# A change to a kernel

A Trainium2 kernel in raw Bass. Each change is traced through the code before it is run; then its result is given, and at the end why.

## The inputs

From the reference program:

~~~python
kernel_name = 'mk_lm_tower_d1_tok_ids768_r4_78cf5c'
~~~

The reference program's inputs, by name, type and shape:

~~~text
x: int32 [8, 512]
L0_tok_quantum_params: float32 [8000, 3, 6, 2]
L0_tok_post_w: float32 [192, 6]
L0_tok_post_b: float32 [192]
L0_attn_W_qkv: float32 [192, 576]
L0_attn_b_qkv: float32 [576]
L0_ffn_Wg: float32 [192, 8]
L0_ffn_W1: float32 [8, 192, 384]
L0_ffn_b1: float32 [8, 384]
L0_ffn_W2: float32 [8, 384, 192]
L0_ffn_b2: float32 [8, 192]
~~~

## The kernel

This version passes the check below. Parts that the changes do not touch are left out, as marked.

~~~python
import itertools
import math
from contextlib import ExitStack
import numpy as np
import concourse.bass as bass
from concourse import mybir
ALU = mybir.AluOpType
ACT = mybir.ActivationFunctionType
AX = mybir.AxisListType
F32 = mybir.dt.float32
I32 = mybir.dt.int32
U32 = mybir.dt.uint32
BF16 = mybir.dt.bfloat16
QUBITS = 6
LAYERS = 3
ANGLES = LAYERS * QUBITS * 2
EPS = 1e-5
ROUNDER = 1.5 * 2.0 ** 23
TWO_PI_HIGH = 6.28125
TWO_PI_LOW = 2 * math.pi - TWO_PI_HIGH
PI_BELOW = 3.1415925
CHUNK_BATCHES = (4, 4)
def build(nc, token_ids, angles, emb_two, emb_raw, qkv_w, gate_w, up_w, down_w, out):
    P = 128
    TOKENS = token_ids.shape[0] * token_ids.shape[1]
    BATCHES, SEQ = token_ids.shape
    D = qkv_w.shape[1] // 3
    D1 = D - P
    K1 = D1 + 1
    TILES = SEQ // P
    T = TOKENS // P
    E = gate_w.shape[1]
    HID = up_w.shape[1] // E
    HC = HID // P
    SCALE = 1.0 / math.sqrt(D)
    REGION = TOKENS + P
    STEP = 4
    BLOCKS = 2 * TOKENS // P + E - 1
    STEPS = -(-BLOCKS // STEP)
    ROWS = E * REGION + 2 * STEP * P
    RING = 4
    RESULTS = 8
    CHUNKS = len(CHUNK_BATCHES)
    LAST = [sum(CHUNK_BATCHES[:c + 1]) for c in range(CHUNKS)]
    TILE0 = [(LAST[c] - CHUNK_BATCHES[c]) * TILES for c in range(CHUNKS)]
    COUNT = [n * TILES for n in CHUNK_BATCHES]
    CT = max(COUNT)
    LATE = [LAST[c] - 2 for c in range(CHUNKS - 1)]
    ANGLE_TILES = (16, 11, 5)
    ANGLE_LAST = [sum(ANGLE_TILES[:p + 1]) for p in range(len(ANGLE_TILES))]
    ANGLE_CHUNK = (0, 1, 1)
    GATHERS_EARLY = 4
    FEATURE_BATCHES = (1, 3, 1, 3)
    FEATURE_LAST = [sum(FEATURE_BATCHES[:p + 1]) for p in range(len(FEATURE_BATCHES))]
    USED = ANGLES - QUBITS
    F = P // TILES
    PU = QUBITS + 1
    UNIT = 2 * QUBITS + 3
    GATE = UNIT + 1
    SHARE, DEST = UNIT + 1, UNIT + 2
    SHIFT = QUBITS + 2
    routed = nc.dram_tensor("routed", (ROWS, F), F32, kind="Internal").ap()
    ids_view = token_ids.rearrange("b (p j) -> p b j", j=TILES)
    out_rows = out.rearrange("b s d -> (b s) d")
    out_view = out.rearrange("b (p j) d -> b p (j d)", j=TILES)
    ctx = ExitStack()
    with ctx:
        def sb(name, shape, dt=F32):
            return ctx.enter_context(nc.sbuf_tensor(name, shape, dt))
        def sem(name):
            return ctx.enter_context(nc.semaphore(name))
        ids = sb("ids", [P, BATCHES, TILES], I32)
        theta_all = sb("theta_all", [P, T, ANGLES])
        angle_stages = sb("angle_stages", [P, 3, CT, ANGLES])
# ... lines 75 to 78 left out
        def table(name, *dims):
            return sb(name, [P, int(np.prod(dims)) * CT]), dims
# ... lines 81 to 109 left out
        before = sb("before", [P, P], BF16)
# ... lines 111 to 214 left out
        bank_a = ctx.enter_context(nc.psum_tensor("bank_a", [P, TILES, 512], F32))
        bank_b = ctx.enter_context(nc.psum_tensor("bank_b", [P, 2, 512], F32))
        bank_c = ctx.enter_context(nc.psum_tensor("bank_c", [P, 512], F32))
        bank_d = ctx.enter_context(nc.psum_tensor("bank_d", [P, 512], F32))
# ... lines 219 to 262 left out
        keys_done = sem("keys_done")
        keys_copied = sem("keys_copied")
        wt_done = sem("wt_done")
        wt_copied = sem("wt_copied")
# ... lines 267 to 269 left out
        queries_done = sem("queries_done")
        queries_copied = sem("queries_copied")
        st_done = sem("st_done")
        exp_done = sem("exp_done")
# ... lines 274 to 312 left out
        def blocks_of(s):
            return range(s * STEP, min(s * STEP + STEP, BLOCKS))
        def part_of(b):
            return [b < n for n in FEATURE_LAST].index(True)
        def part_tiles(p):
            c = [FEATURE_LAST[p] <= n for n in LAST].index(True)
            first = (FEATURE_LAST[p] - FEATURE_BATCHES[p]) * TILES
            return c, first, FEATURE_LAST[p] * TILES
        def angle_tiles(p):
            return ANGLE_CHUNK[p], ANGLE_LAST[p] - ANGLE_TILES[p], ANGLE_LAST[p]
        def of(entry, n):
            tensor, dims = entry
            names = "abcd"[0:len(dims)]
            return tensor[:, 0:int(np.prod(dims)) * n].rearrange(
                f"p ({' '.join(names)} t) -> p {' '.join(names)} t", **dict(zip(names, dims)))
# ... lines 328 to 379 left out
        def _(pool):
# ... lines 381 to 391 left out
            def gather_angles(first, last):
                for t in range(first, last):
                    b, j = divmod(t, TILES)
                    p = [t < n for n in ANGLE_LAST].index(True)
                    pool.indirect_dma_start(out=theta_all[:, t, :], out_offset=None, in_=angles,
                                            in_offset=bass.IndirectOffsetOnAxis(ids[:, b, j:j + 1], 0)
                                            ).then_inc(angles_in[p], 16)
# ... lines 399 to 402 left out
            def pstep(instruction):
                psteps[0] += 1
                instruction.then_inc(pair_step, 1)
            def pjoin():
                pool.wait_ge(pair_step, psteps[0])
# ... lines 408 to 431 left out
                pool.tensor_tensor(la[:, 2, :, 1], d2[:, 5:6].to_broadcast(two), r[:, 1, 0:3:2], ALU.mult)
                pool.tensor_tensor(lt[:, 0], lr[:, 0], r[:, 5, 2], ALU.mult)
                pool.tensor_tensor(lt[:, 1:6:4], lr[:, 4:6], r[:, 5, 2:3].to_broadcast(two), ALU.mult)
                pool.tensor_tensor(lt[:, 2:7:4], lr[:, 1:3], lv[:, 1:2].to_broadcast(two), ALU.mult)
                pool.tensor_tensor(lt[:, 3], lr[:, 3], lv[:, 1], ALU.mult)
                pstep(pool.tensor_tensor(lt[:, 7], lr[:, 6], lv[:, 0], ALU.mult))
                pjoin()
                pool.tensor_tensor(lt[:, 1], lr[:, 8], lt[:, 1], ALU.subtract)
                pool.tensor_tensor(lt[:, 5], lr[:, 7], lt[:, 5], ALU.add)
                pool.tensor_tensor(la[:, 1], la[:, 1], la[:, 2], ALU.add)
                pstep(pool.tensor_tensor(lcx[:, 0], r[:, 0, 0:4].rearrange("p (x z) t -> p x z t", x=2).unsqueeze(2).to_broadcast(
                    [P, 2, 2, 2, n]), la[:, 0].unsqueeze(3).to_broadcast([P, 2, 2, 2, n]), ALU.mult))
                pjoin()
                pool.tensor_tensor(lcx[:, 1, :, :, 0], r[:, 0, 1:6:4].unsqueeze(2).to_broadcast(four), la[:, 1], ALU.mult)
                pstep(pool.tensor_tensor(lcx[:, 1, :, :, 1], r[:, 0, 0:3:2].unsqueeze(2).to_broadcast(four), la[:, 1], ALU.mult))
                pjoin()
                pstep(pool.tensor_tensor(lc[:, 0], lc[:, 0], lc[:, 1], ALU.add))
                pjoin()
                pstep(pool.tensor_tensor(lc[:, 0], lc[:, 0], lt, ALU.mult))
                pjoin()
                pstep(pool.tensor_tensor(lc[:, 0, 0:4], lc[:, 0, 0:4], lc[:, 0, 4:8], ALU.add))
                pjoin()
                pstep(pool.tensor_tensor(lc[:, 0, 0:2], lc[:, 0, 0:2], lc[:, 0, 2:4], ALU.add))
                pjoin()
                pool.tensor_tensor(of(x_exp, n)[:, 5], lc[:, 0, 0], lc[:, 0, 1], ALU.add).then_inc(last_done, 1)
            def pair_strings(c):
                n = COUNT[c]
                r, t = of(bloch, n), of(turn, n)
                b, e, d2 = of(pair_b, n), of(pair_e, n), of(last_2, n)
                odd, tl = of(parity, n), of(tails, n)
                h, v = of(first_h, n), of(first_w, n)
                lr, lt, lv = of(last_r, n), of(last_t, n), of(last_v, n)
                la = of(last_a, n).rearrange("p k (x m) t -> p k x m t", x=2)
                lc = of(last_c, n)
                lcx = lc.rearrange("p k (x m z) t -> p k x m z t", x=2, m=2)
                s, d, x = of(pair_s, n), of(pair_d, n), of(x_exp, n)
                two, four = [P, 2, n], [P, 2, 2, n]
                pool.wait_ge(ring_ready, 1)
                pool.tensor_tensor(b[:, 3, :, 0], r[:, 0, 2:4], r[:, 1, 2:4], ALU.mult)
                pool.tensor_copy(b[:, 0:3, 0, 0], r[:, 3:6, 2])
                pool.tensor_tensor(odd[:, 1:5:3, 1], r[:, 0:3:2, 1], r[:, 1:4:2, 1], ALU.mult)
                pool.tensor_copy(odd[:, 0, 1], r[:, 0, 1])
                pool.tensor_tensor(h[:, 0:2], r[:, 1, 1:2].to_broadcast(two), r[:, 0, 2:4], ALU.mult)
                pool.tensor_tensor(h[:, 2:4], r[:, 1, 2:3].to_broadcast(two), r[:, 0, 1:4:2], ALU.mult)
                pool.tensor_tensor(e[:, 0, 0], r[:, 0, 2], r[:, 2, 2], ALU.mult)
                pool.tensor_tensor(e[:, 0, 5], r[:, 0, 3], r[:, 1, 3], ALU.mult)
                pool.tensor_tensor(e[:, 1:5, 6], r[:, 1:5, 1], r[:, 2:6, 2], ALU.mult)
                pool.tensor_copy(e[:, 1:5, 8], r[:, 2:6, 1])
                pool.tensor_tensor(lr.rearrange("p (a b) t -> p a b t", a=3),
                                         t[:, 5].unsqueeze(2).to_broadcast([P, 3, 3, n]),
                                         t[:, 0].unsqueeze(1).to_broadcast([P, 3, 3, n]), ALU.mult)
# ... lines 483 to 520 left out
                pjoin()
                pool.tensor_tensor(b[:, :, :, 1], r[:, 2:6, 1].unsqueeze(2).to_broadcast([P, 4, 2, n]), b[:, :, :, 0],
                                         ALU.mult)
                pool.tensor_tensor(e[:, 1:5, 6], e[:, 1:5, 6], b[:, :, 1, 0], ALU.mult)
                pool.tensor_tensor(lcx[:, 1, :, :, 0], r[:, 0, 1:6:4].unsqueeze(2).to_broadcast(four), la[:, 1], ALU.mult)
                pstep(pool.tensor_tensor(lcx[:, 1, :, :, 1], r[:, 0, 0:3:2].unsqueeze(2).to_broadcast(four), la[:, 1], ALU.mult))
                pjoin()
                for z in range(2):
                    pool.tensor_tensor(e[:, 1:5, 3 * z:3 * z + 3], r[:, 1:5, 2 + z].unsqueeze(2).to_broadcast(
                        [P, 4, 3, n]), b[:, :, z], ALU.mult)
                pstep(pool.tensor_tensor(lc[:, 0], lc[:, 0], lc[:, 1], ALU.add))
                pjoin()
                g = e.rearrange("p q (g b) t -> p q g b t", g=3)
                pool.tensor_tensor(g, g, t[:, 1:6].unsqueeze(2).to_broadcast([P, 5, 3, 3, n]), ALU.mult)
                pstep(pool.tensor_tensor(lc[:, 0], lc[:, 0], lt, ALU.mult))
                pjoin()
                pool.tensor_tensor(s, g[:, :, 0:2, 1], g[:, :, 0:2, 2], ALU.subtract)
                pool.tensor_tensor(d[:, :, 2], g[:, :, 2, 0], g[:, :, 2, 1], ALU.add)
                pstep(pool.tensor_tensor(lc[:, 0, 0:4], lc[:, 0, 0:4], lc[:, 0, 4:8], ALU.add))
                pjoin()
                pool.tensor_tensor(d[:, :, 0], g[:, :, 0, 0], s[:, :, 1], ALU.add)
                pool.tensor_tensor(d[:, :, 1], g[:, :, 1, 0], s[:, :, 0], ALU.subtract)
                pool.tensor_tensor(d[:, :, 2], d[:, :, 2], g[:, :, 2, 2], ALU.add)
                pstep(pool.tensor_tensor(lc[:, 0, 0:2], lc[:, 0, 0:2], lc[:, 0, 2:4], ALU.add))
                pjoin()
                pool.tensor_tensor(d, d, t[:, 0:5], ALU.mult)
                pstep(pool.tensor_tensor(x[:, 5], lc[:, 0, 0], lc[:, 0, 1], ALU.add))
                pjoin()
                pstep(pool.tensor_tensor(x[:, 0:5], d[:, :, 0], d[:, :, 1], ALU.add))
                pjoin()
                pstep(pool.tensor_tensor(x[:, 0:5], x[:, 0:5], d[:, :, 2], ALU.add))
                pjoin()
                pool.tensor_tensor(x, x, sin_of(c, 2, 0), ALU.mult).then_inc(pairs_done, 1)
            def rstd1(p):
                c, first, last = part_tiles(p)
                own = slice(first - TILE0[c], last - TILE0[c])
                pool.wait_ge(var1_done, c + 1)
                pool.tensor_tensor(rs1[:, own], ve1[:, own], minus_half[:, own], ALU.pow).then_inc(rs1_done, 1)
            def rstd2(b):
                pool.wait_ge(var2_done, b + 1)
                pool.tensor_tensor(rs2[:, :], ve2[:, :], minus_half[:, 0:TILES], ALU.pow).then_inc(rs2_done, 1)
            def scatter(b, k):
                pool.wait_ge(slot_done, b + 1)
                pool.wait_ge(gates_done, b + 1)
                hold(pool)
                for j in range(TILES):
                    pool.indirect_dma_start(
                        out=routed, out_offset=bass.IndirectOffsetOnAxis(slot[:, b, k, j:j + 1], 0),
                        in_=rows[:, b, k, j, :], in_offset=None).then_inc(scattered, 16)
            def constants():
                step(pool.iota(blk_i[:, :], [[1, BLOCKS]], base=0, channel_multiplier=0))
                step(pool.iota(exp_i[:, :], [[1, E]], base=0, channel_multiplier=0))
                pool.wait_ge(ones_done, 1)
                step(pool.affine_select(out=before_f[:, :], in_=ones[:, :], compare_op=ALU.is_gt, fill=0.0, base=0,
                                        pattern=[[1, P]], channel_multiplier=-1))
                pool.wait_ge(rows_clear, 1)
                step(pool.memset(rows[:, :, :, :, UNIT:UNIT + 1], 1.0))
                for k in range(2):
                    step(pool.iota(rows[:, :, k, :, DEST].bitcast(I32), [[SEQ, BATCHES], [1, TILES]], base=0,
                                   channel_multiplier=TILES))
                join()
                step(pool.tensor_copy(blk[:, :], blk_i[:, :]))
                step(pool.tensor_copy(exp_f[:, :], exp_i[:, :]))
                step(pool.tensor_copy(before[:, :], before_f[:, :]))
                join()
                pool.sem_inc(const_done, 1)
            gather_angles(COUNT[0], COUNT[0] + GATHERS_EARLY)
            join()
            constants()
            last_string(0)
            gather_angles(COUNT[0] + GATHERS_EARLY, ANGLE_LAST[1])
            rstd1(0)
            rstd1(1)
            gather_angles(ANGLE_LAST[1], T)
            pair_strings(1)
            rstd2(0)
            pool.wait_ge(pads_out, 16 * (E + 1))
            for b in range(BATCHES):
                scatter(b, 0)
                if b == 0:
                    rstd1(2)
                    rstd1(3)
                if b + 1 < BATCHES:
                    rstd2(b + 1)
                scatter(b, 1)
            pool.wait_ge(h2_out, 16 * BATCHES)
            pool.wait_ge(order_done, 1)
            for m in range(BLOCKS):
                last_shared = pool.value_load(t_i[0:1, 1, m:m + 1], min_val=1, max_val=BLOCKS + 1)
                pool.wait_ge(y_done, m + 1)
                pool.wait_ge(landed, last_shared)
                hold(pool)
                pool.indirect_dma_start(
                    out=out_rows, out_offset=bass.IndirectOffsetOnAxis(
                        xb[:, m // STEP % RING, m % STEP, DEST:DEST + 1].bitcast(I32), 0),
                    in_=y[:, m % RESULTS, :], in_offset=None, bounds_check=TOKENS - 1,
                    oob_is_err=False, compute_op=ALU.add).then_inc(added[m % RESULTS], 16)
        @block.vector
        def _(dve):
            steps = [0]
            def step(instruction):
# ... lines 622 to 659 left out
            def reduce_angles(p):
                c, first, last = angle_tiles(p)
                theta = theta_all[:, first:last, 0:USED]
                count, near, fold = [a[:, first - TILE0[c]:last - TILE0[c], 0:USED] for a in (turns, turned, folded)]
                dve.wait_ge(angles_in[p], 16 * (last - first))
                cstep(dve.tensor_scalar(count, theta, 1 / (2 * math.pi), ROUNDER, ALU.mult, ALU.add))
                cjoin()
                cstep(dve.tensor_scalar(count, count, ROUNDER, None, ALU.subtract))
                cjoin()
                cstep(dve.scalar_tensor_tensor(theta, count, -TWO_PI_HIGH, theta, ALU.mult, ALU.add))
                cjoin()
                cstep(dve.scalar_tensor_tensor(theta, count, -TWO_PI_LOW, theta, ALU.mult, ALU.add))
                cjoin()
                dve.tensor_scalar(near, theta, PI_BELOW, -PI_BELOW, ALU.min, ALU.max).then_inc(reduced, 1)
                dve.wait_ge(reduced, p + 1)
                dve.scalar_tensor_tensor(fold, near, -1.0, near, ALU.mult, ALU.max).then_inc(folded_done, 1)
# ... lines 676 to 680 left out
            def rotations(c):
                n = COUNT[c]
                r, t = of(bloch, n), of(turn, n)
                both_rows = [P, QUBITS, 2, n]
                if c > 0 and n != COUNT[c - 1]:
                    set_constants(n)
                dve.wait_ge(trig_done, 2 * len([p for p in ANGLE_CHUNK if p <= c]))
# ... lines 688 to 866 left out
            def chain_link(c, k):
                cjoin()
                chain_products(c, k)
                cjoin()
                chain_sum(c, k)
# ... lines 872 to 896 left out
            def both_ends(c):
                n = COUNT[c]
                cjoin()
                dve.wait_ge(pairs_done, 1)
                dve.tensor_tensor(ev[:, TILE0[c]:TILE0[c] + n, 0:QUBITS].rearrange("p t q -> p q t"), of(z_exp, n),
                                  of(x_exp, n), ALU.subtract).then_inc(ev_done, 1)
# ... lines 903 to 966 left out
            def variance1(c):
# ... lines 968 to 977 left out
                form(c, 0, E)
            def features(p):
                c, first, last = part_tiles(p)
                n = last - first
                tiles = slice(first, last)
                own = slice(first - TILE0[c], last - TILE0[c])
                scale = rs1[:, own].unsqueeze(2)
                dve.wait_ge(rs1_done, p + 1)
                dve.tensor_tensor(u[:, tiles, 0:PU], ev[:, tiles, 0:PU], scale.to_broadcast([P, n, PU]), ALU.mult
                                  ).then_inc(u_done, 1)
                step(dve.tensor_tensor(form_s[:, own, 0], form_s[:, own, 0], scale.to_broadcast([P, n, E]), ALU.mult))
                join()
                dve.tensor_tensor(w[:, tiles, 0:E], form_s[:, own, 0], form_w[:, 0, :, PU].unsqueeze(1).to_broadcast([P, n, E]),
                                  ALU.add).then_inc(w_done, 1)
            def row_max(b, h):
                dve.wait_ge(s_done, 2 * b + h + 1)
                dve.tensor_reduce(nmax[:, b % 2, 2 * h:2 * h + 2], bank_a[:, 0:2, :], AX.X, ALU.max, negate=True
                                  ).then_inc(max_done, 1)
            def spread_max(b):
                dve.wait_ge(max_done, 2 * b + 2)
                if b >= 2:
                    dve.wait_ge(queries_done, b - 1)
                dve.tensor_copy(w_rep[:, b % 2, :, :, SHIFT],
                                nmax[:, b % 2, :].unsqueeze(2).to_broadcast([P, TILES, TILES])).then_inc(w_rep_done, 1)
            def context(b):
                dve.wait_ge(pv_done, b + 1)
                pu = bank_c[:, 0:P].rearrange("p (j f) -> p j f", f=F)[:, :, 0:E]
                step(dve.reciprocal(rinv[:, :], pu[:, :, PU]))
                join()
                dve.tensor_tensor(ev[:, b * TILES:(b + 1) * TILES, PU:UNIT], pu,
                                  rinv[:, :].unsqueeze(2).to_broadcast([P, TILES, E]), ALU.mult).then_inc(pu_done, 1)
            def shares(b):
                dve.wait_ge(gap_exp, b + 1)
                step(dve.tensor_scalar(gap_1[:, :], gap_e[:, :], 1.0, None, ALU.add))
                join()
                step(dve.reciprocal(rows[:, b, 0, :, SHARE], gap_1[:, :]))
                join()
                step(dve.tensor_tensor(rows[:, b, 1, :, SHARE], rows[:, b, 0, :, SHARE], gap_e[:, :], ALU.mult))
                join()
                step(dve.tensor_tensor(shared[:, :, :, :], mask[:, b % 2],
                                       rows[:, b, :, :, SHARE:SHARE + 1].to_broadcast([P, 2, TILES, E]), ALU.mult))
                join()
                dve.tensor_tensor(ev[:, b * TILES:(b + 1) * TILES, GATE:GATE + E], shared[:, 0], shared[:, 1], ALU.add
                                  ).then_inc(gates_done, 1)
            def slots(b):
                dve.wait_ge(rank_done, b + 1)
                rank = bank_c[:, P:P + TILES * E].rearrange("p (j e) -> p j e", e=E)
                dve.tensor_tensor(slot_e[:, :, :, :], mask[:, b % 2],
                                  rank.unsqueeze(1).to_broadcast([P, 2, TILES, E]), ALU.mult).then_inc(rank_read, 1)
                dve.wait_ge(rank_read, b + 1)
                step(dve.tensor_reduce(slot_r[:, :, :], slot_e[:, :, :, :], AX.X, ALU.add))
                join()
                dve.scalar_tensor_tensor(slot[:, b], choice[:, b % 2], float(REGION), slot_r[:, :, :],
                                         ALU.mult, ALU.add).then_inc(slot_done, 1)
# ... lines 1032 to 1042 left out
            def route(b):
# ... lines 1044 to 1053 left out
                step(dve.tensor_tensor(
                    mask[:, b % 2], choice[:, b % 2].unsqueeze(3).to_broadcast([P, 2, TILES, E]),
                    exp_f[:, :].unsqueeze(1).unsqueeze(1).to_broadcast([P, 2, TILES, E]), ALU.is_equal))
                join()
                step(dve.tensor_tensor(both[:, b, 0:TILES, :], mask[:, b % 2, 0], mask[:, b % 2, 1], ALU.add))
                join()
                with nc.allow_low_precision(reason="whole numbers up to 32 are exact in bfloat16"):
                    dve.tensor_reduce(both[:, b + 1, TILES, :], both[:, b].rearrange("p j e -> p e j"), AX.X, ALU.add
                                      ).then_inc(mask_done, 1)
            def normed(b):
                dve.wait_ge(rs2_done, b + 1)
                dve.tensor_tensor(gap_2[:, :], gap[:, :], rs2[:, :], ALU.mult).then_inc(gap_done, 1)
                step(dve.tensor_tensor(
                    rows[:, b, :, :, 0:UNIT], ev[:, b * TILES:(b + 1) * TILES, 0:UNIT].unsqueeze(1).to_broadcast(
                        [P, 2, TILES, UNIT]),
                    rs2[:, :].unsqueeze(1).unsqueeze(3).to_broadcast([P, 2, TILES, UNIT]), ALU.mult))
            for part in circuit_parts[1:5]:
                part(0)
            expectations(0)
            weights()
            variance1(0)
            features(0)
            features(1)
            reduce_angles(1)
            for i in range(-2, BATCHES + 2):
                late = i in LATE
                if i == 2:
                    dve.wait_ge(const_done, 1)
                if i >= 2:
                    variance2(i - 2)
                    route(i - 2)
                if i - 1 in LATE:
                    row_max(i + 1, 0)
                    features(3)
                if 1 <= i <= BATCHES:
                    context(i - 1)
                if 0 <= i + 1 < BATCHES:
                    row_max(i + 1, 1)
                    spread_max(i + 1)
                if i == 0:
                    rotations(1)
                    chain_start(1)
                if i == 1:
                    chain_link(1, 3)
                    chain_link(1, 4)
                if i == 2:
                    normed(0)
                if i >= 2:
                    slots(i - 2)
                if i == 2:
                    shares(0)
                if i + 2 < BATCHES and not late:
                    row_max(i + 2, 0)
                if i == -1:
                    reduce_angles(2)
                if i == 0:
                    chain_link(1, 1)
                    chain_link(1, 2)
                if i == 1:
                    chain_ends(1)
                if late:
                    both_ends(1)
                    variance1(1)
                    features(2)
                if i > 2:
                    normed(i - 2)
                    shares(i - 2)
            dve.wait_ge(count_done, 1)
            step(dve.tensor_scalar(count_i[:, 0:2], bank_a[:, 0, 0:2 * E].rearrange("p (h e) -> p h e", h=2), float(P - 1),
                                   None, ALU.add))
            step(dve.tensor_copy(count_i[:, 2], bank_a[:, 0, E:2 * E]))
            join()
            step(dve.tensor_scalar(nblk_i[:, :, :], count_i[:, :, :], 7, None, ALU.arith_shift_right))
            join()
            step(dve.tensor_copy(nblk[:, :, :], nblk_i[:, :, :]))
            step(dve.tensor_copy(cum[:, 0, :], nblk_i[:, 0, :]))
            join()
            step(dve.tensor_scalar(skip[:, :], nblk[:, 0, :], -float(P), float(REGION), ALU.mult, ALU.add))
            c = 0
            for shift in (1, 2, 4):
                step(dve.tensor_copy(cum[:, 1 - c, 0:shift], cum[:, c, 0:shift]))
                step(dve.tensor_tensor(cum[:, 1 - c, shift:E], cum[:, c, shift:E], cum[:, c, 0:E - shift], ALU.add))
                join()
                c = 1 - c
            step(dve.tensor_tensor(ge[:, :, :], blk[:, :].unsqueeze(1).to_broadcast([P, E, BLOCKS]),
                                   cum[:, c, :].unsqueeze(2).to_broadcast([P, E, BLOCKS]), ALU.is_ge))
            step(dve.tensor_tensor(first_late[:, :], cum[:, c, 0:E - 1], nblk[:, 2, 1:E], ALU.add))
            join()
            past = ge[:, 0:E - 1, :]
            step(dve.tensor_reduce(t_exp[:, :], past.rearrange("p e m -> p m e"), AX.X, ALU.add))
# ... lines 1144 to 1196 left out
            for m in range(BLOCKS):
                weighted(m)
                if m % STEP == 1 and m // STEP + 2 < STEPS:
                    expert_of(m // STEP + 2)
        @block.scalar
        def _(act):
            def trig(p):
                c, first, last = angle_tiles(p)
                own = slice(first - TILE0[c], last - TILE0[c])
                act.wait_ge(reduced, p + 1)
                act.activation(sine[:, c % 2, :, own], turned[:, own, 0:USED].rearrange("p t f -> p f t"), ACT.Sin
                               ).then_inc(trig_done, 1)
                act.wait_ge(folded_done, p + 1)
                act.activation(cosine[:, c % 2, :, own], folded[:, own, 0:USED].rearrange("p t f -> p f t"), ACT.Sin,
                               bias=half_pi[:, 0:1], scale=-1.0).then_inc(trig_done, 1)
            def up_copy():
                act.wait_ge(up_done, 1)
                act.copy(up_all[:, :], bank_a[:, 0, 0:HID]).then_inc(up_copied, 1)
            def keys_copy(b):
                act.wait_ge(keys_done, b + 1)
                act.copy(keys_t[:, b % 3, :], bank_d[:, :]).then_inc(keys_copied, 1)
            def wt_copy(b):
                act.wait_ge(wt_done, b + 1)
                act.copy(wt[:, b % 2, :], bank_a[:, 3, 0:P]).then_inc(wt_copied, 1)
            def queries_copy(b):
                act.wait_ge(queries_done, b + 1)
                act.copy(queries_t[:, :], bank_d[:, :]).then_inc(queries_copied, 1)
            def at_copy(b):
                act.wait_ge(at_done, b + 1)
                act.copy(at[:, :], bank_a[:, 2, 0:P]).then_inc(at_copied, 1)
            def a2t_copy(b):
                act.wait_ge(a2t_done, b + 1)
                act.copy(a2t[:, :], bank_a[:, 3, 0:P]).then_inc(a2t_copied, 1)
            def softmax(b, h):
                act.wait_ge(st_done, 2 * b + h + 1)
                if b > 0:
                    act.wait_ge(context_done, b)
                act.activation(prob[:, 2 * h:2 * h + 2, :], bank_b[:, :, :], ACT.Exp).then_inc(exp_done, 1)
            def context_copy(b):
                act.wait_ge(context_done, b + 1)
                act.copy(context_t[:, :], bank_c[:, 0:P]).then_inc(context_copied, 1)
            def h2_copy(b, h):
                act.wait_ge(h2_done, 2 * b + h + 1)
                act.copy(hres[:, b, 2 * h * D:2 * (h + 1) * D].rearrange("p (n d) -> p n d", n=2),
                         bank_a[:, 2:4, 0:D]).then_inc(h2_copied, 1)
            def spread_u(b):
                act.wait_ge(u_done, part_of(b) + 1)
                if b >= 2:
                    act.wait_ge(keys_done, b - 1)
                act.copy(u_rep[:, b % 2, :, :, 0:SHIFT + 1],
                         u[:, b * TILES:(b + 1) * TILES, 0:SHIFT + 1].unsqueeze(2).to_broadcast(
                             [P, TILES, TILES, SHIFT + 1])).then_inc(u_spread, 1)
            def spread_w(b):
                act.wait_ge(w_done, part_of(b) + 1)
                if b >= 2:
                    act.wait_ge(queries_done, b - 1)
                act.copy(w_rep[:, b % 2, :, :, 0:E],
                         w[:, b * TILES:(b + 1) * TILES, 0:E].unsqueeze(2).to_broadcast([P, TILES, TILES, E])
                         ).then_inc(w_spread, 1)
            def gap_exponent(b):
                act.wait_ge(gap_done, b + 1)
                if b > 0:
                    act.wait_ge(gates_done, b)
                act.activation(gap_e[:, :], gap_2[:, :], ACT.Exp).then_inc(gap_exp, 1)
            act.wait_ge(dve_step, 1)
            act.activation(gelu_ahead[:, :], half_pi[:, 0:1], ACT.Sin)
            trig(0)
            up_copy()
            spread_u(0)
            for i in range(-2, BATCHES + 4):
                late = i in LATE
                if 0 <= i < BATCHES:
                    queries_copy(i)
                if 1 <= i <= BATCHES:
                    context_copy(i - 1)
                if 4 <= i:
                    h2_copy(i - 4, 0)
                if -2 < i < BATCHES - 2 and not late:
                    spread_u(i + 2)
                if 0 <= i + 1 < BATCHES:
                    spread_w(i + 1)
                if i == 0:
                    trig(2)
                if 0 <= i < BATCHES:
                    softmax(i, 0)
                if 4 <= i:
                    h2_copy(i - 4, 1)
                if i + 2 < BATCHES and not late:
                    wt_copy(i + 2)
                    keys_copy(i + 2)
                if i == -2:
                    trig(1)
                if 1 <= i <= BATCHES:
                    at_copy(i - 1)
                if i == 2:
                    gap_exponent(0)
                if 0 <= i < BATCHES:
                    softmax(i, 1)
                if 2 < i < BATCHES + 2:
                    gap_exponent(i - 2)
                if 3 <= i < BATCHES + 3:
                    a2t_copy(i - 3)
                if late:
                    wt_copy(i + 2)
                    spread_u(i + 2)
                    keys_copy(i + 2)
            act.activation(gelu_ahead[:, :], half_pi[:, 0:1], ACT.Gelu)
            def gelu(m):
                s, n = divmod(m, STEP)
                act.wait_ge(hid_done, s + 1)
                if m >= STEP:
                    act.wait_ge(y_mm, m - STEP + 1)
                act.activation(hid[:, n, :], bank_a[:, n, 0:HID], ACT.Gelu).then_inc(gelu_done, 1)
            def xt_copy(s):
                act.wait_ge(xt_done, s + 1)
                if s > 0:
                    act.wait_ge(hid_done, s)
                act.copy(xt[:, 0, :], bank_d[:, 0:P]).then_inc(xt_copied, 1)
            def up_now_copy(s):
                act.wait_ge(picked, s + 1)
                if s >= 2:
                    act.wait_ge(hid_done, s - 1)
                act.copy(up_now[:, s % 2, :], bank_c[:, 0:HID]).then_inc(up_now_copied, 1)
            act.wait_ge(table_done, 1)
            first_rows = [act.value_load(t_i[0:1, 0, m:m + 1], min_val=0, max_val=ROWS - P)
                          for m in range(1, STEP, 2)]
            up_now_copy(0)
            act.wait_ge(scattered, 16 * 2 * T)
            for m, row in zip(range(1, STEP, 2), first_rows):
                act.dma_start(xb[:, 0, m, :], routed[bass.ds(row, P), :]).then_inc(block_in[0], 16)
            up_now_copy(1)
            xt_copy(0)
            for m in range(BLOCKS):
                s, n = divmod(m, STEP)
                gelu(m)
                if n == 1 and s + 1 < STEPS:
                    xt_copy(s + 1)
                if n == STEP - 1 and s + 2 < STEPS:
                    up_now_copy(s + 2)
        @block.tensor
        def _(pe):
# ... lines 1338 to 1352 left out
            pe.matmul(bank_a[:, 3, 0:E], lt1[0:D1, 0, :], lt1[0:D1, 0, 0:E], start=False, stop=True
                      ).then_inc(lifted_done, 1)
            pe.wait_ge(lifted_copied, 1)
            pe.matmul(bank_b[:, 0, 0:P], lqk0[:, 0, :], lqk0[:, 1, :], start=True, stop=False)
            pe.matmul(bank_b[:, 0, 0:P], lqk1[:, 0, :], lqk1[:, 1, :], start=False, stop=True).then_inc(score_done, 1)
            pe.wait_ge(m2_centered, 1)
            pe.transpose(bank_c[:, 0:P], m2c[:, 0:P], ident[:, :])
            pe.transpose(bank_c[0:K1, P:2 * P], m2c[:, P:D + 1], ident[:, :]).then_inc(m2t_done, 1)
            pe.wait_ge(m2t_copied, 1)
            pe.matmul(bank_d[:, 0:GATE], mt0[:, :], mt0[:, 0:GATE], start=True, stop=False)
            pe.matmul(bank_d[:, 0:GATE], mt1[0:D1, :], mt1[0:D1, 0:GATE], start=False, stop=True)
            pe.matmul(bank_d[:, GATE:GATE + E], mt0[:, :], wg0[:, :], start=True, stop=False)
            pe.matmul(bank_d[:, GATE:GATE + E], mt1[0:D1, :], wg1[:, :], start=False, stop=True).then_inc(gram_done, 1)
            pe.wait_ge(score_spread, 2)
            pe.wait_ge(ones_done, 1)
            pe.matmul(bank_b[:, 1, 0:2 * E * E], ones[0:F, :], form_d[:, :, :, :].rearrange("p a b f -> p (a b f)"), start=True, stop=True).then_inc(score_rep, 1)
            pe.wait_ge(up_in, 32)
            for e in range(E):
                pe.matmul(bank_a[:, 0, 0:HID], spread0[:, e, :], up0[:, e, :], start=(e == 0), stop=False)
                mm = pe.matmul(bank_a[:, 0, 0:HID], spread1[:, e, :], up1[0:K1, e, :], start=False, stop=(e == E - 1))
            mm.then_inc(up_done, 1)
            def flat(tensor, b):
                return tensor[:, b * TILES:(b + 1) * TILES, :].rearrange("p j f -> p (j f)")
            def keys(b):
                pe.wait_ge(u_spread, b + 1)
                if b == 1:
                    pe.wait_ge(keys_copied, 1)
                if b >= 2:
                    pe.wait_ge(queries_copied, b - 1)
                for j in range(TILES):
                    mm = pe.transpose(bank_d[:, j * P:(j + 1) * P],
                                      u_rep[:, b % 2, j, :, :].rearrange("p g f -> p (g f)"), ident[:, :])
                mm.then_inc(keys_done, 1)
            def factor(b):
                pe.wait_ge(w_done, part_of(b) + 1)
                if b > 0:
                    pe.wait_ge(wt_copied, b)
                if b >= 6:
                    pe.wait_ge(h2_copied, 2 * (b - 5))
                pe.transpose(bank_a[:, 3, 0:P], flat(w, b), ident[:, :]).then_inc(wt_done, 1)
            def queries(b):
                pe.wait_ge(w_spread, b + 1)
                pe.wait_ge(w_rep_done, b + 1)
                pe.wait_ge(keys_copied, min(b + 2, BATCHES))
                for j in range(TILES):
                    mm = pe.transpose(bank_d[:, j * P:(j + 1) * P],
                                      w_rep[:, b % 2, j, :, :].rearrange("p g f -> p (g f)"), ident[:, :])
                mm.then_inc(queries_done, 1)
            def both_scores(bt, bs, h):
                if 0 <= bt < BATCHES:
                    pe.wait_ge(queries_copied, bt + 1)
                    if 2 * bt + h > 0:
                        pe.wait_ge(exp_done, 2 * bt + h)
                if 0 <= bs < BATCHES:
                    pe.wait_ge(keys_copied, bs + 1)
                    pe.wait_ge(wt_copied, bs + 1)
                    if bs == 0:
                        pe.wait_ge(up_copied, 1)
                    if 2 * bs + 1 - h > 0:
                        pe.wait_ge(max_done, 2 * bs + 1 - h)
                for n in range(2):
                    if 0 <= bt < BATCHES:
                        k = 2 * h + n
                        r = slice(k * F, (k + 1) * F)
                        mm = pe.matmul(bank_b[:, n, :], keys_t[r, bt % 3, k * P:(k + 1) * P], queries_t[r, :],
                                       start=True, stop=True)
                        if n == 1:
                            mm.then_inc(st_done, 1)
                    if 0 <= bs < BATCHES:
                        j = 2 * (1 - h) + n
                        r = slice(j * F, (j + 1) * F)
                        mm = pe.matmul(bank_a[:, n, :], wt[r, bs % 2, :], keys_t[r, bs % 3, :], start=True, stop=True)
                        if n == 1:
                            mm.then_inc(s_done, 1)
            def context(b):
                pe.wait_ge(exp_done, 2 * b + 2)
                if b > 0:
                    pe.wait_ge(pu_done, b)
                if b >= 2:
                    pe.wait_ge(rank_read, b - 1)
                for k in range(TILES):
                    for j in range(TILES):
                        mm = pe.matmul(bank_c[j * F:(j + 1) * F, 0:P], u[:, b * TILES + k, :],
                                       prob[:, k, j * P:(j + 1) * P], start=(k == 0), stop=(k == TILES - 1),
                                       skip_group_check=True)
                mm.then_inc(context_done, 1)
            def merged(b):
                pe.wait_ge(context_copied, b + 1)
                pe.transpose(bank_c[:, 0:P], context_t[:, :], ident[:, :]).then_inc(pv_done, 1)
            def a_transpose(b):
                pe.wait_ge(pu_done, b + 1)
                if b > 0:
                    pe.wait_ge(t2_copied, b)
                if b >= 3:
                    pe.wait_ge(h2_copied, 2 * (b - 2))
                pe.transpose(bank_a[:, 2, 0:P], flat(ev, b), ident[:, :]).then_inc(at_done, 1)
            def gram(b):
                pe.wait_ge(at_copied, b + 1)
                pe.matmul(bank_a[:, 2, 2 * P:2 * P + TILES * (GATE + E)], at[:, :],
                          var2_w[:, :, :].rearrange("p j f -> p (j f)"), start=True, stop=True).then_inc(t2_done, 1)
            def ranks(b):
                pe.wait_ge(const_done, 1)
                pe.wait_ge(mask_done, b + 1)
                pe.wait_ge(t2_copied, b + 1)
                pe.wait_ge(pu_done, min(b + 2, BATCHES))
                at_col = P
                pe.matmul(bank_c[:, at_col:at_col + TILES * E], before[:, :],
                          both[:, b, 0:TILES, :].rearrange("p j e -> p (j e)"), start=True, stop=False, skip_group_check=True)
                pe.matmul(bank_c[:, at_col:at_col + TILES * E], ones_b[:, :],
                          both[:, b, TILES:TILES + 1, :].to_broadcast([P, TILES, E]), start=False, stop=False,
                          skip_group_check=True)
                for j in range(1, TILES):
                    mm = pe.matmul(bank_c[:, at_col + j * E:at_col + TILES * E], ones_b[:, :],
                                   both[:, b, 0:TILES - j, :].rearrange("p j e -> p (j e)"), start=False,
                                   stop=(j == TILES - 1), skip_group_check=True)
                mm.then_inc(rank_done, 1)
            def a2_transpose(b):
                pe.wait_ge(gates_done, b + 1)
                pe.wait_ge(wt_copied, min(b + 6, BATCHES))
                if b > 0:
                    pe.wait_ge(h2_copied, 2 * b)
                pe.transpose(bank_a[:, 3, 0:P], flat(ev, b), ident[:, :]).then_inc(a2t_done, 1)
            def residual(b, h):
                pe.wait_ge(a2t_copied, b + 1)
                pe.wait_ge(t2_copied, min(b + 3, BATCHES))
                pe.wait_ge(wt_copied, min(b + 6, BATCHES))
                if 2 * b + h > 0:
                    pe.wait_ge(h2_copied, 2 * b + h)
                for n in range(2):
                    r = slice((2 * h + n) * F, (2 * h + n + 1) * F)
                    mm = pe.matmul(bank_a[:, 2 + n, 0:D], a2t[r, :], m2[r, :], start=True, stop=True)
                mm.then_inc(h2_done, 1)
            pe.wait_ge(weights_done, 3)
            for i in range(-2, BATCHES + 4):
                late = i in LATE
                if 0 <= i < BATCHES:
                    queries(i)
                if 1 <= i <= BATCHES:
                    context(i - 1)
                if 4 <= i:
                    residual(i - 4, 0)
                both_scores(i, i + 1, 0)
                if 4 <= i:
                    residual(i - 4, 1)
                if 1 <= i <= BATCHES:
                    merged(i - 1)
                if i + 2 < BATCHES and not late:
                    factor(i + 2)
                    keys(i + 2)
                if 1 <= i <= BATCHES:
                    a_transpose(i - 1)
                if 2 <= i < BATCHES + 2:
                    ranks(i - 2)
                both_scores(i, BATCHES if late else i + 2, 1)
                if 1 <= i <= BATCHES:
                    gram(i - 1)
                if 3 <= i < BATCHES + 3:
                    a2_transpose(i - 3)
                if late:
                    factor(i + 2)
                    keys(i + 2)
                    both_scores(BATCHES, i + 2, 1)
            pe.matmul(bank_a[:, 0, 0:E], ones_b[:, :], both[:, BATCHES, TILES, :], start=True, stop=True)
            pe.matmul(bank_a[:, 0, E:2 * E], ones_b[:, :], both[:, BATCHES // 2, TILES, :], start=True, stop=True
                      ).then_inc(count_done, 1)
            def block_transpose(s):
                pe.wait_ge(block_in[s % RING], 16 * (STEP * (s // RING) + len(blocks_of(s))))
                if s > 0:
                    pe.wait_ge(xt_copied, s)
                pe.transpose(bank_d[:, 0:P], xb[:, s % RING, :, :].rearrange("p n f -> p (n f)"), ident[:, :]
                             ).then_inc(xt_done, 1)
            def pick_up(s):
                pe.wait_ge(pick_done, s + 1)
                if s > 0:
                    pe.wait_ge(up_now_copied, s)
                pe.matmul(bank_c[:, 0:HID], pick[:, s % 2].rearrange("p n f -> p (n f)"), up_all[:, :],
                          start=True, stop=True).then_inc(picked, 1)
            def up_proj(s):
                pe.wait_ge(xt_copied, s + 1)
                if s > 0:
                    pe.wait_ge(gelu_done, s * STEP)
                pe.wait_ge(up_now_copied, s + 1)
                for c in range(HC):
                    for n in range(len(blocks_of(s))):
                        r = slice(n * F, (n + 1) * F)
                        mm = pe.matmul(bank_a[:, n, c * P:(c + 1) * P], up_now[r, s % 2, c * P:(c + 1) * P], xt[r, 0, :],
                                       start=True, stop=True)
                mm.then_inc(hid_done, 1)
# ... lines 1541 to 1558 left out
            for m in range(BLOCKS):
                s, n = divmod(m, STEP)
                down_proj(m)
                if n == 0 and s + 1 < STEPS:
                    block_transpose(s + 1)
                if n == 1 and s + 1 < STEPS:
                    up_proj(s + 1)
                if n == 2 and s + 2 < STEPS:
                    pick_up(s + 2)
def kernel(x, L0_tok_quantum_params, L0_tok_post_w, L0_tok_post_b, L0_attn_W_qkv, L0_attn_b_qkv, L0_ffn_Wg,
# ... lines 1569 to 1603 left out
    for name in arrays:
        arrays[name] = np.ascontiguousarray(arrays[name])
        aps.append(nc.dram_tensor(name, arrays[name].shape, mybir.dt.from_np(arrays[name].dtype),
                                  kind="ExternalInput").ap())
    out = nc.dram_tensor("out", (x.shape[0], x.shape[1], embed), F32, kind="ExternalOutput").ap()
# ... lines 1609 to 1612 left out
~~~

## The check

Each version is built for the chip and then run in the instruction-level simulator with its race detector on. The run must end, and the outputs must be finite and agree with the reference within bounds. A version can fail by a data race, a semaphore race, a deadlock, NaN or inf, wrong values, a read of memory that it has not written, or a refusal by the build. The simulator fills memory that was never written with NaN and refuses most reads of bytes that still belong to an earlier tile. The race detector takes semaphore waits and drains, with what follows from them, as order. Queue order serves between TensorE's matmuls and transposes, except in the row-tile case below; on another engine it does not order a compute instruction's write after an earlier compute instruction's read, whatever the distance. It also counts as data races, when nothing orders them, two engines on one PSUM bank and 32-partition quadrant, reads included; two matmuls from different row tiles of one tiling mode into one bank and quadrant; and two Pool instructions in which different Q7 cores both read or both write the same 16 partitions, the cores being counted from each operand's start partition. A wait on an engine's compute instruction covers its earlier compute instructions. Most reads of SBUF or PSUM bytes last written under another tensor's name are refused, padding included.

## Change 1, to the kernel above

~~~diff
--- before.py
+++ after.py
@@ -46,6 +46,7 @@
     COUNT = [n * TILES for n in CHUNK_BATCHES]
     CT = max(COUNT)
     LATE = [LAST[c] - 2 for c in range(CHUNKS - 1)]
+    CHUNK_START = LAST[0:CHUNKS - 1]
     ANGLE_TILES = (16, 11, 5)
     ANGLE_LAST = [sum(ANGLE_TILES[:p + 1]) for p in range(len(ANGLE_TILES))]
     ANGLE_CHUNK = (0, 1, 1)
@@ -454,7 +455,7 @@
                 pstep(pool.tensor_tensor(lc[:, 0, 0:2], lc[:, 0, 0:2], lc[:, 0, 2:4], ALU.add))
                 pjoin()
                 pool.tensor_tensor(of(x_exp, n)[:, 5], lc[:, 0, 0], lc[:, 0, 1], ALU.add).then_inc(last_done, 1)
-            def pair_strings(c):
+            def pair_strings(c, between):
                 n = COUNT[c]
                 r, t = of(bloch, n), of(turn, n)
                 b, e, d2 = of(pair_b, n), of(pair_e, n), of(last_2, n)
@@ -543,6 +544,7 @@
                 pool.tensor_tensor(d[:, :, 2], d[:, :, 2], g[:, :, 2, 2], ALU.add)
                 pstep(pool.tensor_tensor(lc[:, 0, 0:2], lc[:, 0, 0:2], lc[:, 0, 2:4], ALU.add))
                 pjoin()
+                between()
                 pool.tensor_tensor(d, d, t[:, 0:5], ALU.mult)
                 pstep(pool.tensor_tensor(x[:, 5], lc[:, 0, 0], lc[:, 0, 1], ALU.add))
                 pjoin()
@@ -592,8 +594,7 @@
             rstd1(0)
             rstd1(1)
             gather_angles(ANGLE_LAST[1], T)
-            pair_strings(1)
-            rstd2(0)
+            pair_strings(1, lambda: rstd2(0))
             pool.wait_ge(pads_out, 16 * (E + 1))
             for b in range(BATCHES):
                 scatter(b, 0)
@@ -1076,18 +1077,21 @@
             features(1)
             reduce_angles(1)
             for i in range(-2, BATCHES + 2):
-                late = i in LATE
+                seam, after = i in LATE, i - 1 in LATE
                 if i == 2:
                     dve.wait_ge(const_done, 1)
                 if i >= 2:
                     variance2(i - 2)
                     route(i - 2)
-                if i - 1 in LATE:
-                    row_max(i + 1, 0)
-                    features(3)
+                if after:
+                    features(2)
                 if 1 <= i <= BATCHES:
                     context(i - 1)
-                if 0 <= i + 1 < BATCHES:
+                if i == 2 or after:
+                    normed(i - 2)
+                if after:
+                    features(3)
+                if 0 <= i + 1 < BATCHES and not after:
                     row_max(i + 1, 1)
                     spread_max(i + 1)
                 if i == 0:
@@ -1096,13 +1100,11 @@
                 if i == 1:
                     chain_link(1, 3)
                     chain_link(1, 4)
-                if i == 2:
-                    normed(0)
                 if i >= 2:
                     slots(i - 2)
-                if i == 2:
-                    shares(0)
-                if i + 2 < BATCHES and not late:
+                if i == 2 or after:
+                    shares(i - 2)
+                if i + 2 < BATCHES and not seam and not after:
                     row_max(i + 2, 0)
                 if i == -1:
                     reduce_angles(2)
@@ -1111,11 +1113,15 @@
                     chain_link(1, 2)
                 if i == 1:
                     chain_ends(1)
-                if late:
+                if seam:
                     both_ends(1)
                     variance1(1)
-                    features(2)
-                if i > 2:
+                if after:
+                    row_max(i + 1, 0)
+                    row_max(i + 1, 1)
+                    spread_max(i + 1)
+                    row_max(i + 2, 0)
+                if i > 2 and not after:
                     normed(i - 2)
                     shares(i - 2)
             dve.wait_ge(count_done, 1)
@@ -1264,16 +1270,16 @@
             up_copy()
             spread_u(0)
             for i in range(-2, BATCHES + 4):
-                late = i in LATE
+                seam, after = i in LATE, i - 1 in LATE
                 if 0 <= i < BATCHES:
                     queries_copy(i)
                 if 1 <= i <= BATCHES:
                     context_copy(i - 1)
                 if 4 <= i:
                     h2_copy(i - 4, 0)
-                if -2 < i < BATCHES - 2 and not late:
+                if -2 < i < BATCHES - 2 and not seam and not after:
                     spread_u(i + 2)
-                if 0 <= i + 1 < BATCHES:
+                if 0 <= i + 1 < BATCHES and not after:
                     spread_w(i + 1)
                 if i == 0:
                     trig(2)
@@ -1281,7 +1287,7 @@
                     softmax(i, 0)
                 if 4 <= i:
                     h2_copy(i - 4, 1)
-                if i + 2 < BATCHES and not late:
+                if i + 2 < BATCHES and not seam and not after:
                     wt_copy(i + 2)
                     keys_copy(i + 2)
                 if i == -2:
@@ -1294,12 +1300,15 @@
                     softmax(i, 1)
                 if 2 < i < BATCHES + 2:
                     gap_exponent(i - 2)
+                if after:
+                    for b in (i + 1, i + 2):
+                        spread_u(b)
+                        wt_copy(b)
+                        keys_copy(b)
+                        if b == i + 1:
+                            spread_w(b)
                 if 3 <= i < BATCHES + 3:
                     a2t_copy(i - 3)
-                if late:
-                    wt_copy(i + 2)
-                    spread_u(i + 2)
-                    keys_copy(i + 2)
             act.activation(gelu_ahead[:, :], half_pi[:, 0:1], ACT.Gelu)
             def gelu(m):
                 s, n = divmod(m, STEP)
@@ -1375,10 +1384,10 @@
                 return tensor[:, b * TILES:(b + 1) * TILES, :].rearrange("p j f -> p (j f)")
             def keys(b):
                 pe.wait_ge(u_spread, b + 1)
-                if b == 1:
-                    pe.wait_ge(keys_copied, 1)
+                if b == 1 or b - 2 in CHUNK_START:
+                    pe.wait_ge(keys_copied, b)
                 if b >= 2:
-                    pe.wait_ge(queries_copied, b - 1)
+                    pe.wait_ge(queries_copied, b if b - 1 in CHUNK_START else b - 1)
                 for j in range(TILES):
                     mm = pe.transpose(bank_d[:, j * P:(j + 1) * P],
                                       u_rep[:, b % 2, j, :, :].rearrange("p g f -> p (g f)"), ident[:, :])
@@ -1393,7 +1402,10 @@
             def queries(b):
                 pe.wait_ge(w_spread, b + 1)
                 pe.wait_ge(w_rep_done, b + 1)
-                pe.wait_ge(keys_copied, min(b + 2, BATCHES))
+                if b + 1 in CHUNK_START:
+                    pe.wait_ge(queries_copied, b)
+                else:
+                    pe.wait_ge(keys_copied, min(b + 2, BATCHES))
                 for j in range(TILES):
                     mm = pe.transpose(bank_d[:, j * P:(j + 1) * P],
                                       w_rep[:, b % 2, j, :, :].rearrange("p g f -> p (g f)"), ident[:, :])
@@ -1484,34 +1496,38 @@
                 mm.then_inc(h2_done, 1)
             pe.wait_ge(weights_done, 3)
             for i in range(-2, BATCHES + 4):
-                late = i in LATE
+                seam, after = i in LATE, i - 1 in LATE
                 if 0 <= i < BATCHES:
                     queries(i)
                 if 1 <= i <= BATCHES:
                     context(i - 1)
                 if 4 <= i:
                     residual(i - 4, 0)
-                both_scores(i, i + 1, 0)
+                both_scores(i, BATCHES if after else i + 1, 0)
                 if 4 <= i:
                     residual(i - 4, 1)
                 if 1 <= i <= BATCHES:
                     merged(i - 1)
-                if i + 2 < BATCHES and not late:
+                if i + 2 < BATCHES and not seam and not after:
                     factor(i + 2)
                     keys(i + 2)
                 if 1 <= i <= BATCHES:
                     a_transpose(i - 1)
                 if 2 <= i < BATCHES + 2:
                     ranks(i - 2)
-                both_scores(i, BATCHES if late else i + 2, 1)
+                both_scores(i, BATCHES if seam or after else i + 2, 1)
                 if 1 <= i <= BATCHES:
                     gram(i - 1)
-                if 3 <= i < BATCHES + 3:
-                    a2_transpose(i - 3)
-                if late:
+                if after:
+                    factor(i + 1)
+                    keys(i + 1)
+                    both_scores(BATCHES, i + 1, 1)
+                    both_scores(BATCHES, i + 1, 0)
                     factor(i + 2)
                     keys(i + 2)
                     both_scores(BATCHES, i + 2, 1)
+                if 3 <= i < BATCHES + 3:
+                    a2_transpose(i - 3)
             pe.matmul(bank_a[:, 0, 0:E], ones_b[:, :], both[:, BATCHES, TILES, :], start=True, stop=True)
             pe.matmul(bank_a[:, 0, E:2 * E], ones_b[:, :], both[:, BATCHES // 2, TILES, :], start=True, stop=True
                       ).then_inc(count_done, 1)
~~~

### Trace

1. The diff, hunk by hunk.
 - New `CHUNK_START = LAST[0:CHUNKS - 1]`, a Python list.
 - `pair_strings(c, between)` gains a callback, called after the last `lc[:, 0, 0:2]` add.
 - `between()` is now `rstd2(0)`: `var2_done`, `rs2_done`, `ve2`, `rs2`.
 - DVE loop: `late` becomes `seam`/`after`. `features(2)`, `features(3)`, `normed`, `shares`, `row_max` and `spread_max` move: `rs1`, `u`, `w`, `gap_2`, `rows`, `nmax`, `w_rep`, `bank_a` banks 0 and 1.
 - ACT loop: `spread_u`, `wt_copy`, `keys_copy` and `spread_w` for two batches move into an `after` block: `u_rep`, `wt`, `keys_t`, `bank_d`, bank 3 of `bank_a`.
 - PE `keys`: new waits on `keys_copied` and `queries_copied`. PE `queries`: one wait replaced.
 - PE loop: `factor`, `keys` and `both_scores` for two batches go into an `after` block; `a2_transpose` follows it.

2. Numbers. `CHUNK_BATCHES` is (4, 4), so BATCHES = 8, LAST = [4, 8], LATE = [2], CHUNK_START = [4]. `seam` holds at i = 2 only and `after` at i = 3 only. FEATURE_LAST = [1, 4, 5, 8], so `part_of(4)` = 2 and `part_of(5)` = 3.

3. Can `rstd2(0)` inside `pair_strings(1)` form a cycle? It waits `var2_done` ≥ 1. `variance2(0)` opens DVE trip i = 2, while `both_ends(1)`, which waits `pairs_done`, comes at the end of that trip. `normed(0)` waits `rs2_done` ≥ 1 between them, and Pool reaches `between()` without `pairs_done`. Some waits of `pair_strings` are left out; the printed one on another engine is `ring_ready`. No cycle shows in printed lines.

4. Does `ve2` or `rs2` get overwritten early? `variance2(1)` at DVE i = 3 comes after `normed(0)`, whose wait on `rs2_done` covers Pool's read of `ve2`. `rstd2(1)` waits `var2_done` ≥ 2, raised after DVE's `normed(0)`. Those orders stand.

5. DVE i = 3: `variance2(1)`, `route(1)`, `features(2)`, `context(2)`, `normed(1)`, `features(3)`, `slots(1)`, `shares(1)`, then `row_max(4, 0)`, `row_max(4, 1)`, `spread_max(4)`, `row_max(5, 0)`. `features(2)` needs `rs1_done` ≥ 3. Pool gives it with `rstd1(2)` after `scatter(0, 0)`, which needs `slot_done` and `gates_done` ≥ 1, both from DVE i = 2. `normed(1)` needs `rs2_done` ≥ 2, from `rstd2(1)`, which follows `rstd1(3)`. Is `gap_2` still being read by ACT then? `shares(0)` waited `gap_exp` ≥ 1 beforehand. This trip is free up to the row maxima.

6. PE trips near the seam:
 - i = 1: `factor(3)`, `keys(3)`, `both_scores(1, 3, 1)` raises `s_done` to 7.
 - i = 2: `queries(2)`, `context(1)`, `both_scores(2, 3, 0)` raises it to 8, then `merged(1)`, `a_transpose(1)`, `ranks(0)`, `both_scores(2, 8, 1)`, `gram(1)`.
 - i = 3: `queries(3)`, `context(2)`, `both_scores(3, 8, 0)`, `merged(2)`, `a_transpose(2)`, `ranks(1)`, `both_scores(3, 8, 1)`, `gram(2)`, `factor(4)`, `keys(4)`, `both_scores(8, 4, 1)`, `both_scores(8, 4, 0)`, `factor(5)`, `keys(5)`, `both_scores(8, 5, 1)`, `a2_transpose(0)`.
 - i = 4 begins with `queries(4)`.

7. `queries(3)`: `b + 1 in CHUNK_START` is true, so it waits `queries_copied` ≥ 3. The previous user of `bank_d` is `queries(2)`, and `queries(2)` had waited `keys_copied` ≥ 4. The bank is free.

8. `keys(4)`: is `bank_d` free? `b - 1` is 3, not in [4], so the wait is `queries_copied` ≥ 3, while the bank's last writer is `queries(3)`. That alone would be too weak. But `pe.wait_ge(u_spread, b + 1)` asks for 5, and ACT issues `spread_u(4)` at i = 3 after `queries_copy(3)`. ACT is strict FIFO by the Trainium skill's TensorE page, and the check lets a wait on an engine's compute instruction cover its earlier compute instructions. The bank is released through `u_spread`.

9. ACT's `after` block: `spread_u(4)` needs `u_done` ≥ 3 and `keys_done` ≥ 3; `wt_copy(4)` needs `wt_done` ≥ 5; `keys_copy(4)` needs `keys_done` ≥ 5; `spread_w(4)` needs `w_done` ≥ 3 and `queries_done` ≥ 3. All come from `features(2)`, `factor(4)`, `keys(4)` and `queries(2)`. `both_scores(8, 4, 1)` then asks `max_done` ≥ 8 and `both_scores(8, 4, 0)` asks 9, supplied by `row_max(3, 1)` and `row_max(4, 0)`. These advance.

10. `keys(5)`, still in PE trip i = 3. `u_spread` ≥ 6 is met by `spread_u(5)` once `features(3)` is done. The first condition, `b == 1 or b - 2 in CHUNK_START`, tests 3 in [4] and is false. The second line is `pe.wait_ge(queries_copied, b if b - 1 in CHUNK_START else b - 1)`. With b = 5, `b - 1` = 4 is in [4], so the wait is `queries_copied` ≥ 5.
 Who supplies the fifth increment? `queries_copy(b)` increments once per batch, and the fifth is `queries_copy(4)` at ACT i = 4. It waits `queries_done` ≥ 5. The fifth `queries_done` comes from `queries(4)`, the first call of PE trip i = 4, which lies behind `keys(5)` on the same PE stream.
 PE therefore waits on an increment that only its own later instruction can cause.

11. Can anything else raise `queries_copied`? In the printed code only `queries_copy` increments it, and ACT runs it for i = 0 to 7. By PE's wait the count is 4, from batches 0 to 3. An unprinted increment is not assumed. The `wait_ge` stands in PE's stream, so the transposes behind it cannot be issued first.

12. What follows the stall? ACT stands at `wt_copy(5)` or `keys_copy(5)`: `factor(5)` precedes the wait, so `wt_copy(5)` passes and `keys_copy(5)` waits `keys_done` ≥ 6. DVE stands at `row_max(5, 0)` needing `s_done` ≥ 11, which stays at 10. Pool then lacks `slot_done` for batch 2. Nothing outside the loop of waits moves it.

13. The remaining place: `keys(6)` would wait `keys_copied` ≥ 6, and the run does not reach it. Both conditions in `keys` fall one batch late against the new order, where `keys(4)` follows `queries(3)` and `keys(5)` follows `keys(4)`.

14. Weighing: no earlier race was found in the printed lines, and `keys(4)` is covered by `u_spread`. The `queries_copied` ≥ 5 wait in `keys(5)` cannot be met on any schedule. The forecast is that the run hangs at PE trip i = 3, with ACT, DVE and Pool stopped behind it.

Verdict before the run: it deadlocks (chance of passing: 3 in 100).

### Result

The version deadlocked.

~~~text
DeadlockException: Deadlock detected!
simulate(): machine quiescent with 31 timeline(s) still parked — deadlock:
  core 0 I-1494: parked on SemWait { wait: SyncWait { sync_type: semaphore, id: 165, ant_name: Some("var2_done"), wait_mode: sem_ge_imm, wait_value: Some(3), wait_reg: None }, receive_overhead_ns: 35 }
  core 0 I-3223: parked on SemWait { wait: SyncWait { sync_type: semaphore, id: 150, ant_name: Some("s_done"), wait_mode: sem_ge_imm, wait_value: Some(11), wait_reg: None }, receive_overhead_ns: 7 }
  core 0 I-3949: parked on SemWait { wait: SyncWait { sync_type: semaphore, id: 146, ant_name: Some("keys_done"), wait_mode: sem_ge_imm, wait_value: Some(6), wait_reg: None }, receive_overhead_ns: 8 }
[cut]
~~~

## Trying a fix

Step 10 found it, and step 13 the batch-late tests. I-3949 is ACT wanting `keys_done` 6, I-3223 DVE wanting `s_done` 11; the cut list omits PE. `keys(5)` must wait `keys_copied` 5, and `keys(4)` `queries_copied` 4: test `b - 1` and `b` in `keys`.

~~~diff
--- before.py
+++ after.py
@@ -1385,8 +1385,8 @@
             def keys(b):
                 pe.wait_ge(u_spread, b + 1)
-                if b == 1 or b - 2 in CHUNK_START:
+                if b == 1 or b - 1 in CHUNK_START:
                     pe.wait_ge(keys_copied, b)
                 if b >= 2:
-                    pe.wait_ge(queries_copied, b if b - 1 in CHUNK_START else b - 1)
+                    pe.wait_ge(queries_copied, b if b in CHUNK_START else b - 1)
                 for j in range(TILES):
                     mm = pe.transpose(bank_d[:, j * P:(j + 1) * P],
~~~

`keys(4)` now waits for the copy of `queries(3)`, and `keys(5)` for the copy of `keys(4)` with `queries_copied` 4 already reached. ACT supplies each before it needs the waiting transpose. `keys(6)` returns to `queries_copied` 5, supplied after `queries(4)`. The `s_done` counts then reach 11 and 12 in order. The risk left is a race in the left-out variance code or a second stall behind the seam; no printed line shows one. Chance of passing: 90 in 100.

The patched version passed the check.

The run confirms that the deadlock is gone and no race shows; the patched version was not run on a chip. The patch cures the fault and gives up nothing of the change. Two claims need correcting. "must wait" is too strong: `u_spread` ≥ 5 and 6 already cover both copies, so lowering `keys(5)` to 4 alone cures it. "`keys(6)` returns to `queries_copied` 5" is false: it already asked for that, and loses `keys_copied` ≥ 6.

## Why change 1 failed

The rule comes from the code: a semaphore wait cannot be met if its increment, here made by ACT, depends on an instruction that follows the wait on the same in-order stream. Before the change `keys(4)` asked for `b - 1` = 3 and `keys(5)` for 4, both reachable. A chip would hang too; the Trainium skill's page on debugging hangs names unsatisfiable waits as a usual cause.

The trace in hindsight. The forecast was right, by the real cause: steps 10 and 11 decided it, and step 12's stalls of ACT and DVE match the message. Step 12 misplaces Pool: the message has an engine on `var2_done` ≥ 3, which `rstd2(2)` on Pool waits for before `scatter(2, 0)` could ask for the `slot_done` of batch 2. Step 1 is loose on `spread_w`, which moves into the `after` block for batch 4 only, not for two batches. Step 9 leaves out one source: the `keys_done` ≥ 3 that `spread_u(4)` needs comes from `keys(2)`, not from the calls it lists; `keys(4)` raises the count to 5.

Step 13 is right that both conditions in `keys` fall one batch late: the first, `b - 2 in CHUNK_START`, holds at b = 6, one late against 5 in the patched version, and the second holds at 5, one late against 4.

Step 8's point that `queries_copied` ≥ 3 alone is weak for `keys(4)`, and is covered by `u_spread`, holds; the patched version raises it to 4 directly. Steps 3 and 4 rested partly on left-out lines of `pair_strings` and `variance2`.

To carry over. When a loop is reordered around one special trip, recount each wait constant with real batch numbers and check that its increment does not depend, directly or through another engine, on a later call on the waiting engine's own stream.
